# A change to a kernel

A Trainium2 kernel in raw Bass. Each change is traced through the code before it is run; then its result is given, and at the end why.

## The inputs

From the reference program:

~~~python
kernel_name = 'mk_adj_resnorm_d1_adj_r2_98479e'
_drawn_inputs = setup_inputs
def setup_inputs(seed: int=0):
    np.random.seed(seed)
    _w = jnp.asarray
    def _rec_inputs():
        import jax
        import jax.numpy as jnp
        _gk = jax.random.key(seed)
        x = 7.22e-05 + 1 * jax.random.normal(jax.random.fold_in(_gk, 1), (128, 64, 256), jnp.float32)
        _a = jax.random.bernoulli(jax.random.fold_in(_gk, 2), 0.125, (64, 64))
        adj = _a.astype(jnp.int32)
        return (x, adj)
    x, adj = _rec_inputs()
    def _L0_gnn_setup():
        import jax, jax.numpy as jnp
        import numpy as np
        LEAKY_ALPHA = 0.01
        NEG_INF = -1000000000.0
        LN_EPS = 1e-05
        def _gat_heads(x, adj, W, a):
            O = W.shape[-1]
            Wh = jnp.einsum('bnf,hfo->bhno', x, W)
            f1 = jnp.einsum('bhno,ho->bhn', Wh, a[:, :O])
            f2 = jnp.einsum('bhno,ho->bhn', Wh, a[:, O:])
            e = f1[:, :, :, None] + f2[:, :, None, :]
            e = jnp.where(e > 0, e, LEAKY_ALPHA * e)
            e = jnp.where(adj[None, None] > 0, e, NEG_INF)
            attn = jax.nn.softmax(e, axis=-1)
            return jnp.einsum('bhnm,bhmo->bhno', attn, Wh)
        key = jax.random.key(seed)
        ks = jax.random.split(key, 10)
        B, N, F_in, F_hid, H, F_out, D_ff = (8, 1024, 256, 256, 4, 256, 256)
        s = 0.05
        return {'enc_inputs': jax.random.normal(ks[0], (B, N, F_in), jnp.float32), 'adj': jax.random.randint(ks[1], (N, N), 0, 2, jnp.int32), 'W_heads': jax.random.normal(ks[2], (H, F_in, F_hid), jnp.float32) * s, 'a_heads': jax.random.normal(ks[3], (H, 2 * F_hid), jnp.float32) * s, 'W_out': jax.random.normal(ks[4], (H * F_hid, F_out), jnp.float32) * s, 'a_out': jax.random.normal(ks[5], (2 * F_out,), jnp.float32) * s, 'w1': jax.random.normal(ks[6], (F_out, D_ff), jnp.float32) * s, 'b1': jnp.zeros((D_ff,), jnp.float32), 'w2': jax.random.normal(ks[7], (D_ff, F_out), jnp.float32) * s, 'b2': jnp.zeros((F_out,), jnp.float32), 'ln_gamma': jnp.ones((F_out,), jnp.float32), 'ln_beta': jnp.zeros((F_out,), jnp.float32)}
    _L0_gnn_all = _L0_gnn_setup()
    _L0_gnn_in = {k: v for k, v in _L0_gnn_all.items() if k in ('W_heads', 'a_heads', 'W_out', 'a_out', 'w1', 'b1', 'w2', 'b2', 'ln_gamma', 'ln_beta')}
    del _L0_gnn_all
    return {'x': x, 'adj': adj, 'L0_gnn_W_heads': _L0_gnn_in['W_heads'], 'L0_gnn_a_heads': _L0_gnn_in['a_heads'], 'L0_gnn_W_out': _L0_gnn_in['W_out'], 'L0_gnn_a_out': _L0_gnn_in['a_out'], 'L0_gnn_w1': _L0_gnn_in['w1'], 'L0_gnn_b1': _L0_gnn_in['b1'], 'L0_gnn_w2': _L0_gnn_in['w2'], 'L0_gnn_b2': _L0_gnn_in['b2'], 'L0_gnn_ln_gamma': _L0_gnn_in['ln_gamma'], 'L0_gnn_ln_beta': _L0_gnn_in['ln_beta']}
def setup_inputs(seed=0):
    import zlib
    import numpy as np
    out = dict(_drawn_inputs(seed))
    spreads = {'L0_gnn_b1': (0.0, 0.1),
     'L0_gnn_b2': (0.0, 0.1),
     'L0_gnn_ln_gamma': (1.0, 0.2),
     'L0_gnn_ln_beta': (0.0, 0.1)}
    factors = {}
    for name, (base, spread) in spreads.items():
        noise = np.random.default_rng([zlib.crc32(name.encode()), seed]).standard_normal(out[name].shape)
        drawn = base * np.exp(spread * noise) if base else spread * noise
        out[name] = jnp.asarray(drawn.astype(out[name].dtype))
    for name, factor in factors.items():
        out[name] = (out[name] * factor).astype(out[name].dtype)
    return out
~~~

## The kernel

This version passes the check below. Parts that the changes do not touch are left out, as marked.

~~~python
from contextlib import ExitStack
import numpy as np
import concourse.bass as bass
from concourse import mybir
F32 = mybir.dt.float32
F32R = mybir.dt.float32r
BF16 = mybir.dt.bfloat16
I32 = mybir.dt.int32
ALU = mybir.AluOpType
ACT = mybir.ActivationFunctionType
X = mybir.AxisListType.X
P = 128
T = 4
BIG = float(2.0 ** 100)
ALPHA = 0.01
EPS = 1e-5
def build(nc, x, adj, W_heads, a_heads, W_out, a_out, w1, b1, w2, b2, ln_gamma, ln_beta, out):
    B, N, F = x.shape
    HD, _, O = W_heads.shape
    FT, OT = F // P, O // P
    KT = HD * OT
    GROUPS = B * N // (P * T)
    ROWS = P * T
    WC = O + 2
# ... lines 25 to 30 stand in the diff
        def sb(name, shape, dt=F32):
            return ctx.enter_context(nc.sbuf_tensor(name, [P] + shape, dt))[:]
        def sem(name):
            return ctx.enter_context(nc.semaphore(name))
        ident = sb("ident", [P])
# ... lines 36 to 42 stand in the diff
        mask_b = sb("mask_b", [2, HD, N], BF16)
        half = sb("half", [T])
        W_hi, W_lo = sb("W_hi", [FT, HD, O], F32R), sb("W_lo", [FT, HD, O], F32R)
        Wo_hi, Wo_lo = sb("Wo_hi", [KT, WC], F32R), sb("Wo_lo", [KT, WC], F32R)
        w1_hi, w1_lo = sb("w1_hi", [OT, O], F32R), sb("w1_lo", [OT, O], F32R)
        w2_hi, w2_lo = sb("w2_hi", [OT, O], F32R), sb("w2_lo", [OT, O], F32R)
        score_w = sb("score_w", [FT, 2, HD])
# ... lines 50 to 63 stand in the diff
        h_full = [h_work[:, i * OT * ROWS:(i + 1) * OT * ROWS].rearrange("p (o n) -> p o n", o=OT) for i in range(2)]
# ... lines 65 to 77 stand in the diff
        spare = sb("spare", [1])
        st1, mv1 = sb("st1", [T, 6]), sb("mv1", [T, 2])
# ... lines 80 to 111 stand in the diff
        h_min = sem("h_min")
        hh_done, hl_done = sem("hh_done"), sem("hl_done")
        w_done, w_hi_s, w_lo_s = sem("w_done"), sem("w_hi_s"), sem("w_lo_s")
        g12_out, diag2_ready = sem("g12_out"), sem("diag2_ready")
        s2_done, sm2, exp2 = sem("s2_done"), sem("sm2"), sem("exp2")
        pt2_done, pt2_hi, pt2_lo = sem("pt2_done"), sem("pt2_hi"), sem("pt2_lo")
        o_done, o_expd, o_min, o_elu = sem("o_done"), sem("o_expd"), sem("o_min"), sem("o_elu")
        oh_done, ol_done = sem("oh_done"), sem("ol_done")
        h1_done, h1_relu = sem("h1_done"), sem("h1_relu")
        h1h_done, h1l_done = sem("h1h_done"), sem("h1l_done")
        ff_done = sem("ff_done")
        ln1, ln1_pow, ln1_norm = sem("ln1"), sem("ln1_pow"), sem("ln1_norm")
        xr_loaded, resid = sem("xr_loaded"), sem("resid")
        ln2, ln2_pow, ln2_norm = sem("ln2"), sem("ln2_pow"), sem("ln2_norm")
# ... lines 126 to 178 stand in the diff
                load_xr(p - 1)
            periods(sp, period)
            sp.wait_ge(stored, 16 * GROUPS)
        @block.gpsimd
        def _(pool):
            g_ = nc.gpsimd
            g_.memset(ident, 0.0).then_inc(s_const, 1)
            pool.wait_ge(s_const, 1)
# ... lines 187 to 217 stand in the diff
                if h == 0 and later(g):
                    pool.wait_ge(w_done, 2 * g)
                pool.wait_ge(h_elu, 4 * g + h + 1)
                pool.wait_ge(hh_done, 4 * g + h + 1)
                g_.tensor_sub(h_lo[:, h], h_full[h % 2], h_hi[:, h].bitcast(F32)).then_inc(hl_done, 1)
            def o_low(g):
# ... lines 224 to 229 left out
                g_.tensor_sub(o_lo, o_full, o_hi.bitcast(F32)).then_inc(ol_done, 1)
            def inverse_root(g, ln, mv_eps, rs, done):
# ... lines 232 to 234 left out
                g_.tensor_tensor(rs, mv_eps, half, ALU.pow).then_inc(done, 1)
            def residual(g):
                if not has(g):
                    return
                pool.wait_ge(xr_loaded, 16 * (g + 1))
                g_.tensor_add(xr, xr, beta_sb.unsqueeze(1).broadcast_to([P, T, O])).then_inc(resid, 1)
# ... lines 241 to 288 stand in the diff
                act.wait_ge(sm2, 9 * g + 6)
                s_.activation(e2, e2, ACT.Exp).then_inc(exp2, 1)
            def pt_high(g, u):
                if not has(g):
                    return
                act.wait_ge(pt_done, 2 * g + u + 1)
                if u == 0 and later(g):
                    act.wait_ge(y_done, 4 * g)
                copy(att1T_hi[:, 2 * u:2 * u + 2].rearrange("p t h n -> p t (h n)"), light[u]).then_inc(pt_hi, 1)
            def y_high(g, t):
                if not has(g):
                    return
                act.wait_ge(y_done, 4 * g + t + 1)
                if t == 0 and later(g):
                    act.wait_ge(h_done, 4 * g)
                copy(Y_hi[:, :, :, t].rearrange("p f h n -> p (f h) n"),
                     heavy[t % 2].rearrange("p f (h n) -> p (f h) n", n=P)).then_inc(y_hi, 1)
            def h_exps(g, h):
# ... lines 307 to 311 left out
                s_.activation(h_full[h % 2], heavy[h % 2], ACT.Exp).then_inc(h_expd, 1)
            def h_high(g, h):
# ... lines 314 to 318 left out
                copy(h_hi[:, h], h_full[h % 2]).then_inc(hh_done, 1)
# ... lines 320 to 333 left out
            def o_exps(g):
# ... lines 335 to 337 left out
                if later(g):
                    act.wait_ge(ol_done, g)
                s_.activation(o_full, light[1], ACT.Exp).then_inc(o_expd, 1)
            def o_high(g):
# ... lines 342 to 346 left out
                copy(o_hi, o_full).then_inc(oh_done, 1)
            def h1_act(g):
# ... lines 349 to 354 left out
                s_.activation(h1_full[:, 1], light[1][:, 1], ACT.Relu, bias=b1_sb[:, 1:2]).then_inc(h1_relu, 1)
# ... lines 356 to 358 left out
                copy(h1_hi, h1_full).then_inc(h1h_done, 1)
            def norm(dst, src, rs, nm, done):
                for t in range(T):
                    last = s_.activation(dst[:, t], src[:, t], ACT.Identity, bias=nm[:, t:t + 1], scale=rs[:, t:t + 1])
                last.then_inc(done, 1)
            def norm_1(g):
# ... lines 365 to 367 left out
                if later(g):
                    act.wait_ge(resid, 3 * g)
                norm(yn, tiles(light[1], O), rs1, nm1, ln1_norm)
            def norm_2(g):
# ... lines 372 to 378 stand in the diff
                h_high(p, 0)
                h_exps(p, 1)
                exp_2(p - 1)
# ... lines 382 to 390 left out
                h_high(p, 3)
                y_high(p + 1, 1)
                o_exps(p - 1)
# ... lines 394 to 403 stand in the diff
        @block.vector
        def _(dve):
            v_ = nc.vector
            setup = [0]
            def link(ins):
                setup[0] += 1
                ins.then_inc(s_setup, 1)
# ... lines 411 to 459 stand in the diff
                    dve.wait_ge(read, g)
                J = e.shape[1]
                own_b = own.unsqueeze(2).broadcast_to([P, J, N])
                v_.reduce_max(mx, psum, axis=X).then_inc(sm, 1)
# ... lines 464 to 467 left out
                v_.scalar_tensor_tensor(e, e, ALPHA, e, ALU.mult, ALU.max).then_inc(sm, 1)
                dve.wait_ge(sm, 9 * g + 3)
                v_.scalar_tensor_tensor(ml, mx, ALPHA, mx, ALU.mult, ALU.max).then_inc(sm, 1)
                dve.wait_ge(sm, 9 * g + 5)
                v_.tensor_sub(e, e, ml.unsqueeze(2).broadcast_to([P, J, N])).then_inc(sm, 1)
            def softmax(g, exp, sm, e, z, att, transposed, n):
                dve.wait_ge(exp, g + 1)
                J = e.shape[1]
                v_.reduce_sum(z, e, axis=X).then_inc(sm, 1)
                dve.wait_ge(sm, 9 * g + 7)
                v_.reciprocal(z, z).then_inc(sm, 1)
# ... lines 479 to 487 stand in the diff
            def row(ap):
                return ap.rearrange("p t h -> p (t h)")
            def scores_1(g):
                if has(g):
                    scores(g, s_done, sm1, tiles(light[0], HD * N).rearrange("p t (h m) -> p (t h) m", m=N),
# ... lines 493 to 499 stand in the diff
                           g12[:, :, 0:1].rearrange("p t c -> p (t c)"), e2, mx2, ml2, exp2)
            def softmax_2(g):
                if has(g):
                    softmax(g, exp2, sm2, e2, z2, att2, pt2_done, 1)
            def pt_low(g, u):
# ... lines 505 to 507 left out
                if u == 0 and later(g):
                    dve.wait_ge(y_done, 4 * g)
                hi, lo = ((a[:, 2 * u:2 * u + 2].rearrange("p t h n -> p t (h n)")) for a in (att1T_hi, att1T_lo))
                v_.tensor_sub(lo, light[u], hi.bitcast(F32)).then_inc(pt_lo, 1)
            def y_low(g, t):
# ... lines 513 to 517 left out
                hi, lo = (a[:, :, :, t].rearrange("p f h n -> p (f h) n") for a in (Y_hi, Y_lo))
                v_.tensor_sub(lo, heavy[t % 2].rearrange("p f (h n) -> p (f h) n", n=P), hi.bitcast(F32)
                              ).then_inc(y_lo, 1)
            def h_finish(g, h):
# ... lines 522 to 525 left out
                v_.tensor_scalar(full, full, 1.0, -1.0, ALU.min, ALU.add).then_inc(h_min, 1)
                dve.wait_ge(h_min, 4 * g + h + 1)
                v_.tensor_max(full, heavy[h % 2], full).then_inc(h_elu, 1)
            def w_low(g, u):
                if not has(g):
                    return
                dve.wait_ge(w_hi_s, 2 * g + u + 1)
                if u == 0 and later(g):
# ... lines 534 to 542 stand in the diff
                dve.wait_ge(pt2_hi, g + 1)
                if later(g):
                    dve.wait_ge(o_done, g)
                v_.tensor_sub(att2T_lo.rearrange("p t n -> p (t n)"), light[1][:, 0],
                              att2T_hi.rearrange("p t n -> p (t n)").bitcast(F32)).then_inc(pt2_lo, 1)
            def o_finish(g):
# ... lines 549 to 551 left out
                v_.tensor_scalar(o_full, o_full, 1.0, -1.0, ALU.min, ALU.add).then_inc(o_min, 1)
                dve.wait_ge(o_min, g + 1)
                v_.tensor_max(o_full, light[1], o_full).then_inc(o_elu, 1)
            def h1_low(g):
# ... lines 556 to 560 left out
                v_.tensor_sub(h1_lo, h1_full, h1_hi.bitcast(F32)).then_inc(h1l_done, 1)
            def stats(g, ln, src, st, mv, ve):
                for t in range(T):
                    last = v_.bn_stats(st[:, t], src[:, t])
                last.then_inc(ln, 1)
                dve.wait_ge(ln, 4 * g + 1)
                v_.memset(spare, 0.0)
                for t in range(T):
                    last = v_.bn_aggr(mv[:, t], st[:, t])
                last.then_inc(ln, 1)
                dve.wait_ge(ln, 4 * g + 2)
                v_.tensor_scalar(ve.unsqueeze(2), mv[:, :, 1:2], EPS, None, ALU.add).then_inc(ln, 1)
# ... lines 573 to 576 left out
            def stats_1(g):
                if has(g):
# ... lines 579 to 581 left out
                    stats(g, ln1, tiles(light[1], O), st1, mv1, ve1)
# ... lines 583 to 585 left out
            def stats_2(g):
                if has(g):
# ... lines 588 to 594 stand in the diff
            def period(p):
                shift_1(p - 2)
# ... lines 597 to 611 left out
                scores_1(p + 2)
                w_low(p, 0)
                softmax_1(p + 2)
                h1_low(p - 1)
                stats_2(p - 2)
# ... lines 617 to 623 stand in the diff
            def three(out_, pairs, first=True, last=True):
                n = len(pairs)
                for i, ((ahi, alo), (bhi, blo)) in enumerate(pairs):
                    mm(out_, ahi, bhi, start=first and i == 0, stop=False)
                    mm(out_, ahi, blo, start=False, stop=False)
                    ins = mm(out_, alo, bhi, start=False, stop=last and i == n - 1)
                return ins
            pe.wait_ge(s_front, 1)
# ... lines 632 to 648 stand in the diff
                                 score_w[:, ft].rearrange("p w h -> p (w h)"), start=ft == 0, stop=ft == FT - 1)
                ins.then_inc(f_done, 1)
# ... lines 651 to 679 stand in the diff
                        pe.wait_ge(h_elu, 4 * (g - 1) + 3 + t)
# ... lines 681 to 689 stand in the diff
                    return
                if h == 0:
# ... lines 692 to 698 stand in the diff
                    o = slice(ot * P, (ot + 1) * P)
                    ins = three(heavy[h % 2][:, ot],
                                [((W_hi[:, ft, h, o], W_lo[:, ft, h, o]),
                                  (Y_hi[:, ft, h].rearrange("p t n -> p (t n)"), Y_lo[:, ft, h].rearrange("p t n -> p (t n)")))
                                 for ft in range(FT)])
                ins.then_inc(h_done, 1)
            def project(g, u):
# ... lines 706 to 713 left out
                for t in range(2 * u, 2 * u + 2):
                    n = slice(t * P, (t + 1) * P)
                    ins = three(heavy[u][:, t - 2 * u, 0:WC],
                                [((h_hi[:, k // OT, k % OT, n], h_lo[:, k // OT, k % OT, n]), (Wo_hi[:, k], Wo_lo[:, k]))
                                 for k in range(KT)])
                ins.then_inc(w_done, 1)
# ... lines 720 to 731 stand in the diff
                    return
                pe.wait_ge(sm2, 9 * g + 9)
                if has(g + 2):
                    pe.wait_ge(pt_lo, 2 * (g + 2) + 2)
                elif later(g):
                    pe.wait_ge(ln1_norm, g)
                for t in range(T):
                    ins = nc.tensor.transpose(light[1][:, 0, t * P:(t + 1) * P], att2[:, t], ident)
                ins.then_inc(pt2_done, 1)
            def attend_2(g):
# ... lines 742 to 745 left out
                for t in range(T):
                    n = slice(t * P, (t + 1) * P)
                    for ot in range(OT):
                        o = slice(ot * P, (ot + 1) * P)
                        ins = three(light[1][:, ot, n], [((wh_hi[:, t, o], wh_lo[:, t, o]), (att2T_hi[:, t], att2T_lo[:, t]))])
                ins.then_inc(o_done, 1)
            def ffn_in(g):
                if not has(g):
                    return
                pe.wait_ge(ol_done, g + 1)
                for ft in range(OT):
                    f = slice(ft * P, (ft + 1) * P)
                    ins = three(light[1][:, ft], [((w1_hi[:, ot, f], w1_lo[:, ot, f]), (o_hi[:, ot], o_lo[:, ot]))
                                                  for ot in range(OT)])
                ins.then_inc(h1_done, 1)
            def ffn_out(g):
# ... lines 762 to 764 left out
                ps = tiles(light[1], O)
                for t in range(T):
                    n = slice(t * P, (t + 1) * P)
                    mm(ps[:, t], ones_b, b2_rows, start=True, stop=False)
                    three(ps[:, t], [((h1_hi[:, ft, n], h1_lo[:, ft, n]), (w2_hi[:, ft], w2_lo[:, ft])) for ft in range(OT)],
                          first=False, last=False)
                    for ot in range(OT):
                        o = slice(ot * P, (ot + 1) * P)
                        mm(ps[:, t, o], o_hi[:, ot, n], ident_r, start=False, stop=False)
                        ins = mm(ps[:, t, o], o_lo[:, ot, n], ident_r, start=False, stop=ot == OT - 1)
# ... lines 775 to 781 stand in the diff
                head(p, 2)
                att_transpose(p + 1, 0)
# ... lines 784 to 801 left out
def kernel(**inputs):
# ... lines 803 to 812 left out
    shape = inputs["x"].shape
# ... lines 814 to 816 left out
~~~

## The check

Each version is built for the chip and then run in the instruction-level simulator with its race detector on. The run must end, and the outputs must be finite and agree with the reference within bounds. A version can fail by a data race, a semaphore race, a deadlock, NaN or inf, wrong values, a read of memory that it has not written, or a refusal by the build. The simulator fills memory that was never written with NaN and refuses most reads of bytes that still belong to an earlier tile. The race detector takes semaphore waits and drains, with what follows from them, as order. Queue order serves between TensorE's matmuls and transposes, except in the row-tile case below; on another engine it does not order a compute instruction's write after an earlier compute instruction's read, whatever the distance. It also counts as data races, when nothing orders them, two engines on one PSUM bank and 32-partition quadrant, reads included; two matmuls from different row tiles of one tiling mode into one bank and quadrant; and two Pool instructions in which different Q7 cores both read or both write the same 16 partitions, the cores being counted from each operand's start partition. A wait on an engine's compute instruction covers its earlier compute instructions. Most reads of SBUF or PSUM bytes last written under another tensor's name are refused, padding included.

## Change 1, to the kernel above

~~~diff
--- before.py
+++ after.py
@@ -25,6 +25,8 @@
     assert N * 2 == P and F == O == 256 and HD == 4
     x_rows = x.rearrange("b n f -> (b n) f")
     out_rows = out.rearrange("b n f -> (b n) f")
+    def graphs(g):
+        return x[bass.ds(g * 2 * T, 2 * T)].rearrange("b m f -> m b f")
     def rows(ap, g):
         return ap[bass.ds(g * ROWS, ROWS), :].rearrange("(t p) f -> p t f", p=P)
     with ExitStack() as ctx:
@@ -36,7 +38,7 @@
         ident_r = sb("ident_r", [P], F32R)
         ident_b = sb("ident_b", [P], BF16)
         ident64 = sb("ident64", [N])
-        block_ones = sb("block_ones", [P])
+        block_ones = sb("block_ones", [P], F32R)
         ones_b = sb("ones_b", [P], BF16)
         adj_sb = sb("adj_sb", [N], I32)
         mask64 = sb("mask64", [N])
@@ -50,14 +52,16 @@
         b1_sb = sb("b1_sb", [OT])
         b2_rows = sb("b2_rows", [O], BF16)
         gamma_sb, beta_sb = sb("gamma_sb", [O]), sb("beta_sb", [O])
-        x_sb = sb("x_sb", [T, F])
-        x_hi, x_lo = sb("x_hi", [T, F], F32R), sb("x_lo", [T, F], F32R)
+        x_sb = sb("x_sb", [2 * T, F])
+        x_split = sb("x_split", [2 * T, F], F32R)
         f12 = sb("f12", [2, T, HD])
-        score_work = sb("score_work", [2, T * HD * N])
-        diag, e1 = (score_work[:, i].rearrange("p (t h m) -> p t h m", t=T, h=HD) for i in range(2))
-        xT = score_work[:, 1].rearrange("p (f n) -> p f n", f=FT)
+        f2_hi, f2_lo = sb("f2_hi", [T, HD], F32R), sb("f2_lo", [T, HD])
+        diag = sb("diag", [2, T, HD, N], F32R)
+        score_work = sb("score_work", [3, T * HD * N])
+        e1 = score_work[:, 0].rearrange("p (t h m) -> p t h m", t=T, h=HD)
+        att1 = score_work[:, 1:3].rearrange("p i k -> p (i k)").rearrange("p (t h d m) -> p t h d m", t=T, h=HD, d=2)
+        xT = score_work[:, 0].rearrange("p (f n) -> p f n", f=FT)
         mx1, ml1, z1 = sb("mx1", [T, HD]), sb("ml1", [T, HD]), sb("z1", [T, HD])
-        att1 = sb("att1", [T, HD, P])
         att1T_hi, att1T_lo = sb("att1T_hi", [T, HD, P], F32R), sb("att1T_lo", [T, HD, P], F32R)
         Y_hi, Y_lo = sb("Y_hi", [FT, HD, T, P], F32R), sb("Y_lo", [FT, HD, T, P], F32R)
         h_work = sb("h_work", [max(2 * OT * ROWS, KT * WC)])
@@ -65,13 +69,14 @@
         h_hi, h_lo = sb("h_hi", [HD, OT, ROWS], F32R), sb("h_lo", [HD, OT, ROWS], F32R)
         wh_hi, wh_lo = sb("wh_hi", [T, O], F32R), sb("wh_lo", [T, O], F32R)
         g12 = sb("g12", [T, 2])
-        diag2 = sb("diag2", [T, N])
-        e2 = sb("e2", [T, N])
+        g2_hi, g2_lo = sb("g2_hi", [T], F32R), sb("g2_lo", [T])
+        diag2 = diag.rearrange("p i t h m -> p (i t h m)")[:, 0:2 * T * N].rearrange("p (i t m) -> p i t m", i=2, t=T)
+        e2 = score_work[:, 0, 0:T * N].rearrange("p (t m) -> p t m", m=N)
         mx2, ml2, z2 = sb("mx2", [T]), sb("ml2", [T]), sb("z2", [T])
         att2 = sb("att2", [T, P])
         att2T_hi, att2T_lo = sb("att2T_hi", [T, P], F32R), sb("att2T_lo", [T, P], F32R)
-        o_work = sb("o_work", [2, OT, ROWS])
-        o_full, h1_full = o_work[:, 0], o_work[:, 1]
+        o_full = sb("o_full", [OT, ROWS])
+        h1_full = o_full
         o_hi, o_lo = sb("o_hi", [OT, ROWS], F32R), sb("o_lo", [OT, ROWS], F32R)
         h1_hi, h1_lo = (a.rearrange("p t h n -> p (t h n)")[:, 0:OT * ROWS].rearrange("p (o n) -> p o n", o=OT)
                         for a in (att1T_hi, att1T_lo))
@@ -80,32 +85,36 @@
         rs1, nm1, ve1 = sb("rs1", [T]), sb("nm1", [T]), sb("ve1", [T])
         st2, mv2 = sb("st2", [T, 6]), sb("mv2", [T, 2])
         rs2, nm2, ve2 = sb("rs2", [T]), sb("nm2", [T]), sb("ve2", [T])
-        tail_work = sb("tail_work", [2, T, O])
-        yn, res = tail_work[:, 0], tail_work[:, 1]
+        yn = sb("yn", [T, O])
         xr = sb("xr", [T, F])
-        a_sb = score_work.rearrange("p i (h w o) -> p (i h) w o", w=2, o=O)
-        Wh_raw = o_work.rearrange("p a o n -> p (a o n)").rearrange("p (t h o) -> p t h o", t=FT, h=HD)
+        a_sb = score_work[:, 0:2].rearrange("p i (h w o) -> p (i h) w o", w=2, o=O)
+        Wh_raw = [yn, o_full.rearrange("p o n -> p (o n)").rearrange("p (h o) -> p h o", h=HD)]
         Wo_raw = h_work[:, 0:KT * WC].rearrange("p (k c) -> p k c", c=WC)
-        prod = res
         w12_raw = yn.rearrange("p (i k) o -> p i k o", i=2)
         ao_sb, b2_sb, b2_r = xr[:, 0:2], xr[:, 2], xr[:, 3]
-        b2_p = res.rearrange("p t o -> p (t o)").bitcast(BF16)[:, 0:3 * O].rearrange("p (i o) -> p i o", i=3)
+        b2_p = sb("b2_p", [O], BF16)
         heavy = [ctx.enter_context(nc.psum_tensor(f"heavy{i}", [P, 2, 512], F32))[:] for i in range(2)]
         light = [ctx.enter_context(nc.psum_tensor(f"light{i}", [P, 2, 512], F32))[:] for i in range(2)]
+        product = [heavy[i // 4].rearrange("p b (c o) -> p (b c) o", o=O)[:, i % 4] for i in range(8)]
         def tiles(ap, c):
             return ap.rearrange("p b (u c) -> p (b u) c", c=c)
-        s_load = sem("s_load")
+        s_load_front, s_load = sem("s_load_front"), sem("s_load")
+        s_load_w12 = sem("s_load_w12")
+        s_adj = sem("s_adj")
         s_const = sem("s_const")
         s_setup = sem("s_setup")
+        s_front = sem("s_front")
+        s_wo = sem("s_wo")
+        s_wcopy = sem("s_wcopy")
         s_weights = sem("s_weights")
-        s_front = sem("s_front")
-        s_wcopy = sem("s_wcopy")
+        s_b2 = sem("s_b2")
         x_loaded = sem("x_loaded")
-        xh_done, x_split = sem("xh_done"), sem("x_split")
+        xh_done, xs_done = sem("xh_done"), sem("xs_done")
         xt_done, xt_out = sem("xt_done"), sem("xt_out")
         f_done, f_out = sem("f_done"), sem("f_out")
         diag_ready = sem("diag_ready")
         s_done, sm1, exp1 = sem("s_done"), sem("sm1"), sem("exp1")
+        att_twice = sem("att_twice")
         pt_done, pt_hi, pt_lo = sem("pt_done"), sem("pt_hi"), sem("pt_lo")
         y_done, y_hi, y_lo = sem("y_done"), sem("y_hi"), sem("y_lo")
         h_done, h_expd, h_elu = sem("h_done"), sem("h_expd"), sem("h_elu")
@@ -126,53 +135,54 @@
         stored = sem("stored")
         block = ctx.enter_context(nc.Block())
         LAST = GROUPS - 1
-        LOADS = 0
         def has(g):
             return not isinstance(g, int) or 0 <= g <= LAST
         def later(g):
             return not isinstance(g, int) or g > 0
-        def periods(eng, period):
-            for p in range(-2, 3):
+        def periods(eng, period, first=-2):
+            for p in range(first, 3):
                 period(p)
             with eng.Fori(3, GROUPS - 2) as p:
                 period(p)
             for p in range(GROUPS - 2, GROUPS + 2):
                 period(p)
-        N_LOADS = 13
         @block.sync
         def _(sp):
-            sp.dma_start(a_sb, a_heads.rearrange("h (w o) -> h w o", w=2).partition_broadcast(P)).then_inc(s_load, 16)
+            sp.dma_start(a_sb, a_heads.rearrange("h (w o) -> h w o", w=2).partition_broadcast(P)).then_inc(s_load_front, 16)
             for ft in range(FT):
-                sp.dma_start(Wh_raw[:, ft], W_heads[:, ft * P:(ft + 1) * P, :].rearrange("h p o -> p h o")).then_inc(s_load, 16)
+                sp.dma_start(Wh_raw[ft], W_heads[:, ft * P:(ft + 1) * P, :].rearrange("h p o -> p h o")).then_inc(s_load_front, 16)
+            for d in range(2):
+                sp.dma_start(x_sb[d * N:(d + 1) * N], graphs(0)).then_inc(x_loaded, 16)
             for b in range(2):
-                sp.dma_start(adj_sb[b * N:(b + 1) * N], adj).then_inc(s_load, 16)
+                sp.dma_start(adj_sb[b * N:(b + 1) * N], adj).then_inc(s_adj, 16)
             sp.dma_start(ao_sb, a_out.rearrange("(w o) -> w o", w=2).partition_broadcast(P)).then_inc(s_load, 16)
             sp.dma_start(Wo_raw[:, :, 0:O], W_out.rearrange("(k p) o -> p k o", p=P)).then_inc(s_load, 16)
-            for i, w in enumerate((w1, w2)):
-                sp.dma_start(w12_raw[:, i], w.rearrange("(k p) o -> p k o", p=P)).then_inc(s_load, 16)
             sp.dma_start(b1_sb, b1.rearrange("(t p) -> p t", p=P), allow_slow_non_contiguous=True).then_inc(s_load, 16)
             for dst, src in ((b2_sb, b2), (gamma_sb, ln_gamma), (beta_sb, ln_beta)):
                 sp.dma_start(dst, src.partition_broadcast(P)).then_inc(s_load, 16)
+            sp.wait_ge(s_weights, 2)
+            for i, w in enumerate((w1, w2)):
+                sp.dma_start(w12_raw[:, i], w.rearrange("(k p) o -> p k o", p=P)).then_inc(s_load_w12, 16)
             def load_x(g):
-                if not has(g):
-                    return
-                if later(g):
-                    sp.wait_ge(x_split, g)
-                    sp.wait_ge(xt_done, g)
-                sp.dma_start(x_sb, rows(x_rows, g)).then_inc(x_loaded, 16)
+                if not has(g) or (isinstance(g, int) and g == 0):
+                    return
+                sp.wait_ge(xs_done, g)
+                sp.wait_ge(xt_done, g)
+                for d in range(2):
+                    sp.dma_start(x_sb[d * N:(d + 1) * N], graphs(g)).then_inc(x_loaded, 16)
             def load_xr(g):
                 if not has(g):
                     return
                 if later(g):
-                    sp.wait_ge(resid, 3 * g)
+                    sp.wait_ge(stored, 16 * g)
                 else:
-                    sp.wait_ge(s_weights, 1)
+                    sp.wait_ge(s_b2, 1)
                 sp.dma_start(xr, rows(x_rows, g)).then_inc(xr_loaded, 16)
             def store(g):
                 if not has(g):
                     return
                 sp.wait_ge(ln2_norm, g + 1)
-                sp.dma_start(rows(out_rows, g), res).then_inc(stored, 16)
+                sp.dma_start(rows(out_rows, g), xr).then_inc(stored, 16)
             def period(p):
                 load_x(p + 2)
                 store(p - 2)
@@ -187,31 +197,42 @@
             g_.affine_select(out=ident, in_=ident, compare_op=ALU.not_equal, fill=1.0, base=0,
                              pattern=[[-1, P]], channel_multiplier=1).then_inc(s_const, 1)
             pool.wait_ge(s_front, 1)
+            def low_part(lo, raw, hi, n):
+                pool.wait_ge(s_wcopy, n)
+                g_.tensor_sub(lo, raw, hi.bitcast(F32)).then_inc(s_weights, 1)
             def split_x(g):
                 if not has(g):
                     return
-                if later(g):
-                    pool.wait_ge(y_done, 4 * g)
                 pool.wait_ge(xh_done, g + 1)
-                g_.tensor_sub(x_lo, x_sb, x_hi.bitcast(F32)).then_inc(x_split, 1)
+                if has(g - 3):
+                    pool.wait_ge(ol_done, g - 2)
+                elif has(g - 2) or g > 0:
+                    pool.wait_ge(diag_ready, 2 * (g + 1))
+                else:
+                    pool.wait_ge(s_weights, 2)
+                s = slice(N, P)
+                g_.tensor_sub(x_split[s], x_sb[s], x_split[s].bitcast(F32)).then_inc(xs_done, 1)
+                pool.wait_ge(xs_done, g + 1)
             def spread_f2(g):
                 if not has(g):
                     return
-                pool.wait_ge(f_out, g + 1)
                 if later(g):
                     pool.wait_ge(s_done, g)
-                g_.tensor_mul(diag.rearrange("p t h m -> p (t h) m"),
-                              ident64.unsqueeze(1).broadcast_to([P, T * HD, N]),
-                              f12[:, 1].rearrange("p t h -> p (t h)").unsqueeze(2).broadcast_to([P, T * HD, N])
-                              ).then_inc(diag_ready, 1)
+                for i, f2 in enumerate((f2_hi.bitcast(F32), f2_lo)):
+                    pool.wait_ge(f_out, 3 * g + 2 + i)
+                    g_.tensor_mul(diag[:, i].rearrange("p t h m -> p (t h) m"),
+                                  ident64.unsqueeze(1).broadcast_to([P, T * HD, N]),
+                                  f2.rearrange("p t h -> p (t h)").unsqueeze(2).broadcast_to([P, T * HD, N])
+                                  ).then_inc(diag_ready, 1)
             def spread_g2(g):
                 if not has(g):
                     return
-                pool.wait_ge(g12_out, 2 * (g + 1))
                 if later(g):
                     pool.wait_ge(s2_done, g)
-                g_.tensor_mul(diag2, ident64.unsqueeze(1).broadcast_to([P, T, N]),
-                              g12[:, :, 1:2].broadcast_to([P, T, N])).then_inc(diag2_ready, 1)
+                for i, g2 in enumerate((g2_hi.bitcast(F32), g2_lo)):
+                    pool.wait_ge(g12_out, 4 * g + 3 + i)
+                    g_.tensor_mul(diag2[:, i], ident64.unsqueeze(1).broadcast_to([P, T, N]),
+                                  g2.unsqueeze(2).broadcast_to([P, T, N])).then_inc(diag2_ready, 1)
             def h_low(g, h):
                 if not has(g):
                     return
@@ -241,48 +262,61 @@
                 pool.wait_ge(ln1_norm, g + 1)
                 g_.tensor_mul(yn, yn, gamma_sb.unsqueeze(1).broadcast_to([P, T, O])).then_inc(resid, 1)
                 pool.wait_ge(resid, 3 * g + 2)
-                if later(g):
-                    pool.wait_ge(stored, 16 * g)
-                g_.tensor_add(res, yn, xr).then_inc(resid, 1)
+                g_.tensor_add(xr, yn, xr).then_inc(resid, 1)
             def period(p):
                 for h in range(HD):
                     h_low(p, h)
                 spread_f2(p + 2)
                 o_low(p - 1)
-                split_x(p + 2)
+                if isinstance(p, int) and p == -2:
+                    low_part(w1_lo, w12_raw[:, 0], w1_hi, 3)
+                    low_part(w2_lo, w12_raw[:, 1], w2_hi, 4)
+                    low_part(Wo_lo, Wo_raw, Wo_hi, 5)
+                else:
+                    split_x(p + 2)
                 residual(p - 2)
                 inverse_root(p - 2, ln2, ve2, rs2, ln2_pow)
                 spread_g2(p)
                 inverse_root(p - 1, ln1, ve1, rs1, ln1_pow)
+            for ft in range(FT):
+                low_part(W_lo[:, ft], Wh_raw[ft], W_hi[:, ft], ft + 1)
+            split_x(0)
             periods(pool, period)
         @block.scalar
         def _(act):
             s_ = nc.scalar
             def copy(dst, src):
                 return s_.activation(dst, src, ACT.Copy)
-            act.wait_ge(s_load, 16 * N_LOADS)
-            copy(W_hi, Wh_raw).then_inc(s_wcopy, 1)
-            copy(w1_hi, w12_raw[:, 0]).then_inc(s_wcopy, 1)
-            copy(w2_hi, w12_raw[:, 1]).then_inc(s_wcopy, 1)
+            act.wait_ge(s_load_front, 16 * 3)
+            for ft in range(FT):
+                copy(W_hi[:, ft], Wh_raw[ft]).then_inc(s_wcopy, 1)
             def x_high(g):
                 if not has(g):
                     return
                 if later(g):
                     act.wait_ge(y_done, 4 * g)
-                act.wait_ge(x_loaded, 16 * (g + 1))
-                copy(x_hi, x_sb).then_inc(xh_done, 1)
+                act.wait_ge(x_loaded, 32 * (g + 1))
+                copy(x_split, x_sb).then_inc(xh_done, 1)
             def xt_copy(g):
                 if not has(g):
                     return
                 act.wait_ge(xt_done, g + 1)
                 if later(g):
                     act.wait_ge(f_done, g)
+                else:
+                    act.wait_ge(s_front, 2)
                 copy(xT, light[0]).then_inc(xt_out, 1)
             def exp_1(g):
                 if not has(g):
                     return
                 act.wait_ge(sm1, 9 * g + 6)
                 s_.activation(e1, e1, ACT.Exp).then_inc(exp1, 1)
+            def repeat_att(g):
+                if not has(g):
+                    return
+                act.wait_ge(sm1, 9 * g + 9)
+                a = att1.rearrange("p t h d m -> p (t h) d m")
+                copy(a[:, :, 1], a[:, :, 0]).then_inc(att_twice, 1)
             def exp_2(g):
                 if not has(g):
                     return
@@ -372,7 +406,8 @@
                 if not has(g):
                     return
                 act.wait_ge(ln2, 4 * g + 4)
-                norm(res, res, rs2, nm2, ln2_norm)
+                norm(xr, xr, rs2, nm2, ln2_norm)
+            x_high(0)
             def period(p):
                 h_exps(p, 0)
                 norm_1(p - 2)
@@ -394,10 +429,18 @@
                 y_high(p + 1, 2)
                 o_high(p - 1)
                 y_high(p + 1, 3)
-                x_high(p + 2)
+                if isinstance(p, int) and p == -2:
+                    act.wait_ge(s_load_w12, 16 * 2)
+                    copy(w1_hi, w12_raw[:, 0]).then_inc(s_wcopy, 1)
+                    copy(w2_hi, w12_raw[:, 1]).then_inc(s_wcopy, 1)
+                    act.wait_ge(s_wo, 1)
+                    copy(Wo_hi, Wo_raw).then_inc(s_wcopy, 1)
+                else:
+                    x_high(p + 2)
                 w_high(p, 0)
                 exp_1(p + 2)
                 h1_act(p - 1)
+                repeat_att(p + 2)
                 w_high(p, 1)
                 norm_2(p - 2)
             periods(act, period)
@@ -411,49 +454,60 @@
                 dve.wait_ge(s_setup, setup[0])
             v_.memset(half, -0.5)
             v_.memset(ones_b, 1.0)
-            v_.memset(att1, 0.0)
             v_.memset(att2, 0.0)
             v_.memset(b2_rows, 0.0)
-            link(v_.memset(block_ones, 0.0))
-            v_.memset(block_ones[0:N, 0:N], 1.0)
-            v_.memset(block_ones[N:P, N:P], 1.0)
+            ones = block_ones.bitcast(F32)
+            link(v_.memset(ones, 0.0))
+            v_.memset(ones[0:N, 0:N], 1.0)
+            v_.memset(ones[N:P, N:P], 1.0)
             dve.wait_ge(s_const, 2)
-            dve.wait_ge(s_load, 16 * N_LOADS)
             v_.tensor_copy(ident_r, ident)
             v_.tensor_copy(ident_b, ident)
-            v_.tensor_scalar(mask64, adj_sb, 0.0, BIG, ALU.is_gt, ALU.mult)
-            link(v_.tensor_add(ident64, ident[:, 0:N], ident[:, N:P]))
-            v_.tensor_scalar(mask_b.rearrange("p u h m -> p (u h) m"), mask64.unsqueeze(1).broadcast_to([P, 2 * HD, N]), -BIG, None, ALU.add)
+            v_.tensor_add(ident64, ident[:, 0:N], ident[:, N:P]).then_inc(s_front, 1)
+            dve.wait_ge(s_load_front, 16 * 3)
             for ft in range(FT):
+                for h in range(HD):
+                    for w in range(2):
+                        last = v_.tensor_tensor_reduce(out=product[2 * h + w], in0=Wh_raw[ft][:, h], in1=a_sb[:, h, w],
+                                                       scale=1.0, scalar=0.0, op0=ALU.mult, op1=ALU.add,
+                                                       accum_out=score_w[:, ft, w, h:h + 1])
+                if ft == 0:
+                    link(last)
+            last.then_inc(s_front, 1)
+            def mask():
+                dve.wait_ge(s_adj, 16 * 2)
+                link(v_.tensor_scalar(mask64, adj_sb, 0.0, BIG, ALU.is_gt, ALU.mult))
+                v_.tensor_scalar(mask_b.rearrange("p u h m -> p (u h) m"), mask64.unsqueeze(1).broadcast_to([P, 2 * HD, N]),
+                                 -BIG, None, ALU.add).then_inc(s_front, 1)
+            def score_columns():
+                dve.wait_ge(s_load, 16 * 6)
                 for w in range(2):
-                    link(v_.tensor_mul(prod, Wh_raw[:, ft], a_sb[:, :, w]))
-                    link(v_.reduce_sum(score_w[:, ft, w], prod, axis=X))
-            v_.engine_nop().then_inc(s_front, 1)
-            for w in range(2):
-                for k in range(0, KT, T):
-                    link(v_.tensor_mul(prod, Wo_raw[:, k:k + T, 0:O], ao_sb[:, w:w + 1].broadcast_to([P, T, O])))
-                    link(v_.reduce_sum(Wo_raw[:, k:k + T, O + w:O + w + 1].rearrange("p k c -> p (k c)"), prod, axis=X))
-            link(v_.tensor_copy(Wo_hi, Wo_raw))
-            v_.tensor_sub(Wo_lo, Wo_raw, Wo_hi.bitcast(F32))
-            link(v_.tensor_copy(b2_p[:, 0], b2_sb))
-            link(v_.tensor_sub(b2_r, b2_sb, b2_p[:, 0]))
-            link(v_.tensor_copy(b2_p[:, 1], b2_r))
-            link(v_.tensor_sub(b2_r, b2_r, b2_p[:, 1]))
-            link(v_.tensor_copy(b2_p[:, 2], b2_r))
-            for i in range(3):
-                v_.tensor_copy(b2_rows[32 * i:32 * i + 1], b2_p[32 * i:32 * i + 1, i])
-            dve.wait_ge(s_wcopy, 3)
-            v_.tensor_sub(W_lo, Wh_raw, W_hi.bitcast(F32))
-            v_.tensor_sub(w1_lo, w12_raw[:, 0], w1_hi.bitcast(F32))
-            v_.tensor_sub(w2_lo, w12_raw[:, 1], w2_hi.bitcast(F32)).then_inc(s_weights, 1)
+                    for k in range(KT):
+                        last = v_.tensor_tensor_reduce(out=product[k], in0=Wo_raw[:, k, 0:O], in1=ao_sb[:, w], scale=1.0,
+                                                       scalar=0.0, op0=ALU.mult, op1=ALU.add,
+                                                       accum_out=Wo_raw[:, k, O + w:O + w + 1])
+                    if w == 0:
+                        link(last)
+                last.then_inc(s_wo, 1)
+            def b2_parts():
+                for i in range(3):
+                    link(v_.tensor_copy(b2_p, b2_r if i else b2_sb))
+                    last = v_.tensor_copy(b2_rows[32 * i:32 * i + 1], b2_p[32 * i:32 * i + 1])
+                    if i < 2:
+                        link(v_.tensor_sub(b2_r, b2_r if i else b2_sb, b2_p))
+                last.then_inc(s_b2, 1)
             def f_copy(g):
                 if not has(g):
                     return
                 dve.wait_ge(f_done, g + 1)
                 if later(g):
-                    dve.wait_ge(diag_ready, g)
+                    dve.wait_ge(diag_ready, 2 * g)
                 v_.tensor_copy(f12, light[0][:, 0, 0:T * 2 * HD].rearrange("p (t w h) -> p w t h", w=2, h=HD)
                                ).then_inc(f_out, 1)
+                dve.wait_ge(f_out, 3 * g + 1)
+                v_.tensor_copy(f2_hi, f12[:, 1]).then_inc(f_out, 1)
+                dve.wait_ge(f_out, 3 * g + 2)
+                v_.tensor_sub(f2_lo, f12[:, 1], f2_hi.bitcast(F32)).then_inc(f_out, 1)
             def scores(g, done, sm, psum, own, e, mx, ml, read):
                 dve.wait_ge(done, g + 1)
                 if later(g):
@@ -479,9 +533,10 @@
                 dve.wait_ge(sm, 9 * g + 8)
                 if later(g):
                     dve.wait_ge(transposed, n * g)
-                for b in range(2):
-                    s = slice(b * N, (b + 1) * N)
-                    last = v_.tensor_mul(att[s, :, s], e[s], z[s].unsqueeze(2).broadcast_to([N, J, N]))
+                halves = [(slice(0, P), slice(0, N))] if att.shape[2] == N else \
+                    [(slice(b * N, (b + 1) * N),) * 2 for b in range(2)]
+                for s, c in halves:
+                    last = v_.tensor_mul(att[s, :, c], e[s], z[s].unsqueeze(2).broadcast_to([s.stop - s.start, J, N]))
                 last.then_inc(sm, 1)
             def flat(ap):
                 return ap.rearrange("p t h m -> p (t h) m")
@@ -493,7 +548,7 @@
                            row(f12[:, 0]), flat(e1), row(mx1), row(ml1), exp1)
             def softmax_1(g):
                 if has(g):
-                    softmax(g, exp1, sm1, flat(e1), row(z1), flat(att1), pt_done, 2)
+                    softmax(g, exp1, sm1, flat(e1), row(z1), att1.rearrange("p t h d m -> p (t h) d m")[:, :, 0], pt_done, 2)
             def scores_2(g):
                 if has(g):
                     scores(g, s2_done, sm2, light[0][:, 0, 0:T * N].rearrange("p (t m) -> p t m", m=N),
@@ -534,9 +589,15 @@
                     dve.wait_ge(o_done, g)
                 t = slice(2 * u, 2 * u + 2)
                 v_.tensor_sub(wh_lo[:, t], heavy[u][:, :, 0:O], wh_hi[:, t].bitcast(F32)).then_inc(w_lo_s, 1)
-                if u == 0 and later(g):
-                    dve.wait_ge(diag2_ready, g)
                 v_.tensor_copy(g12[:, t], heavy[u][:, :, O:WC]).then_inc(g12_out, 1)
+                if u == 1:
+                    g2 = g12[:, :, 1:2].rearrange("p t c -> p (t c)")
+                    if later(g):
+                        dve.wait_ge(diag2_ready, 2 * g)
+                    dve.wait_ge(g12_out, 4 * g + 2)
+                    v_.tensor_copy(g2_hi, g2).then_inc(g12_out, 1)
+                    dve.wait_ge(g12_out, 4 * g + 3)
+                    v_.tensor_sub(g2_lo, g2, g2_hi.bitcast(F32)).then_inc(g12_out, 1)
             def pt2_low(g):
                 if not has(g):
                     return
@@ -588,7 +649,7 @@
                     dve.wait_ge(resid, 3 * g + 3)
                     if later(g):
                         dve.wait_ge(ln2_norm, g)
-                    stats(g, ln2, res, st2, mv2, ve2)
+                    stats(g, ln2, xr, st2, mv2, ve2)
             def shift_2(g):
                 if has(g):
                     shift(g, ln2, ln2_pow, mv2, rs2, nm2)
@@ -617,7 +678,13 @@
                 w_low(p, 1)
                 shift_2(p - 2)
                 stats_1(p - 1)
-            periods(dve, period)
+            mask()
+            f_copy(0)
+            score_columns()
+            scores_1(0)
+            b2_parts()
+            softmax_1(0)
+            periods(dve, period, first=-1)
         @block.tensor
         def _(pe):
             mm = nc.tensor.matmul
@@ -632,17 +699,21 @@
             def x_transpose(g):
                 if not has(g):
                     return
-                pe.wait_ge(x_loaded, 16 * (g + 1))
+                pe.wait_ge(x_loaded, 32 * (g + 1))
                 if has(g - 1):
                     pe.wait_ge(pt_lo, 2 * (g - 1) + 1)
-                for t in range(T):
+                mm(light[0][:, 0, 0:2], ident_b, ident_b[:, 0:2], start=True, stop=True)
+                for b in range(2 * T):
                     for ft in range(FT):
-                        ins = nc.tensor.transpose(light[0][:, ft, t * P:(t + 1) * P], x_sb[:, t, ft * P:(ft + 1) * P], ident)
+                        ins = nc.tensor.transpose(light[0][:, ft, b * N:(b + 1) * N], x_sb[0:N, b, ft * P:(ft + 1) * P],
+                                                  ident[0:N, 0:N])
                 ins.then_inc(xt_done, 1)
             def score_terms(g):
                 if not has(g):
                     return
                 pe.wait_ge(xt_out, g + 1)
+                if not later(g):
+                    pe.wait_ge(s_front, 2)
                 for t in range(T):
                     for ft in range(FT):
                         ins = mm(light[0][:, 0, t * 2 * HD:(t + 1) * 2 * HD], xT[:, ft, t * P:(t + 1) * P],
@@ -651,29 +722,33 @@
             def score_spread(g):
                 if not has(g):
                     return
-                pe.wait_ge(diag_ready, g + 1)
+                if not later(g):
+                    pe.wait_ge(s_front, 3)
+                pe.wait_ge(diag_ready, 2 * (g + 1))
                 for u in range(2):
                     mm(light[0][:, u], ident_b, mask_b.rearrange("p u h m -> p (u h m)"), start=True, stop=False)
-                    ins = mm(light[0][:, u], block_ones, diag[:, 2 * u:2 * u + 2].rearrange("p t h m -> p (t h m)"),
-                             start=False, stop=True)
+                    for i in range(2):
+                        ins = mm(light[0][:, u], block_ones, diag[:, i, 2 * u:2 * u + 2].rearrange("p t h m -> p (t h m)"),
+                                 start=False, stop=i == 1)
                 ins.then_inc(s_done, 1)
             def att_transpose(g, u):
                 if not has(g):
                     return
                 if u == 0:
-                    pe.wait_ge(sm1, 9 * g + 9)
+                    pe.wait_ge(att_twice, g + 1)
                     if has(g - 2):
                         pe.wait_ge(sm2, 9 * (g - 2) + 2)
                 elif has(g - 3):
                     pe.wait_ge(ln1_norm, g - 2)
                 for t in range(2 * u, 2 * u + 2):
                     for h in range(HD):
-                        ins = nc.tensor.transpose(light[u][:, t - 2 * u, h * P:(h + 1) * P], att1[:, t, h], ident)
+                        twice = att1[:, t, h].rearrange("p d m -> p (d m)")
+                        ins = nc.tensor.transpose(light[u][:, t - 2 * u, h * P:(h + 1) * P], twice, ident)
                 ins.then_inc(pt_done, 1)
             def attend(g, t):
                 if not has(g):
                     return
-                pe.wait_ge(x_split, g + 1)
+                pe.wait_ge(xs_done, g + 1)
                 pe.wait_ge(pt_lo, 2 * g + t // 2 + 1)
                 if t < 2:
                     if has(g - 1):
@@ -681,9 +756,12 @@
                 else:
                     pe.wait_ge(y_lo, 4 * g + t - 1)
                 for ft in range(FT):
-                    f = slice(ft * P, (ft + 1) * P)
-                    ins = three(heavy[t % 2][:, ft], [((x_hi[:, t, f], x_lo[:, t, f]),
-                                (att1T_hi[:, t].rearrange("p h n -> p (h n)"), att1T_lo[:, t].rearrange("p h n -> p (h n)")))])
+                    for b in range(2):
+                        n = slice(b * N, (b + 1) * N)
+                        ps = heavy[t % 2][:, ft].rearrange("p (h n) -> p h n", n=P)[:, :, n]
+                        xs = x_split[:, 2 * t + b, ft * P:(ft + 1) * P]
+                        mm(ps, xs, att1T_hi[:, t, :, n], start=True, stop=False)
+                        ins = mm(ps, xs, att1T_lo[:, t, :, n], start=False, stop=True)
                 ins.then_inc(y_done, 1)
             def head(g, h):
                 if not has(g):
@@ -692,7 +770,7 @@
                     pe.wait_ge(y_lo, 4 * g + 4)
                 if h < 2:
                     if has(g - 1):
-                        pe.wait_ge(g12_out, 2 * (g - 1) + h + 1)
+                        pe.wait_ge(g12_out, 4 * (g - 1) + h + 1)
                 else:
                     pe.wait_ge(h_elu, 4 * g + h - 1)
                 for ot in range(OT):
@@ -720,12 +798,13 @@
             def score_spread_2(g):
                 if not has(g):
                     return
-                pe.wait_ge(diag2_ready, g + 1)
+                pe.wait_ge(diag2_ready, 2 * (g + 1))
                 if has(g + 2):
                     pe.wait_ge(sm1, 9 * (g + 2) + 2)
                 ps = light[0][:, 0, 0:T * N]
                 mm(ps, ident_b, mask_b[:, 0].rearrange("p h m -> p (h m)"), start=True, stop=False)
-                ins = mm(ps, block_ones, diag2.rearrange("p t m -> p (t m)"), start=False, stop=True)
+                for i in range(2):
+                    ins = mm(ps, block_ones, diag2[:, i].rearrange("p t m -> p (t m)"), start=False, stop=i == 1)
                 ins.then_inc(s2_done, 1)
             def att2_transpose(g):
                 if not has(g):
@@ -775,7 +854,9 @@
                 ins.then_inc(ff_done, 1)
             def period(p):
                 if isinstance(p, int) and p == 0:
-                    pe.wait_ge(s_weights, 1)
+                    pe.wait_ge(s_weights, 5)
+                if isinstance(p, int) and p == 1:
+                    pe.wait_ge(s_b2, 1)
                 head(p, 0)
                 score_spread_2(p - 1)
                 head(p, 1)
~~~

### Trace

1. Hunks in order.
   - `graphs(g)`: DRAM view of 8 graphs, node-major.
   - `block_ones` becomes F32R.
   - `x_sb` becomes [8, F]. `x_split` replaces `x_hi`/`x_lo`. `f2_hi/lo` are new, `diag` gets its own F32R buffer, and `score_work` has 3 slots holding e1/xT/att1.
   - `g2_hi/lo` are new, `diag2` aliases `diag`, `e2` aliases slot 0, and `h1_full` aliases `o_full`.
   - `res` is gone (now `xr`). `Wh_raw` is the list [yn, o_full view], `w12_raw` is a view of `yn`, and `product` is eight 256-column PSUM pieces.
   - Semaphores are split: `s_load_front`, `s_load`, `s_load_w12`, `s_adj`, `s_wo`, `s_b2`, `xs_done`, `att_twice`.
   - SP: front loads, then a wait on `s_weights` 2, then the w1/w2 loads; load_x, load_xr and store change.
   - Pool: `low_part`, `split_x`, and both spreads in hi/lo parts; the residual goes into `xr`.
   - ACT: per-ft W_hi copies, `repeat_att`, norm_2 on `xr`, and late w1/w2/Wo copies.
   - DVE: setup by `tensor_tensor_reduce`, mask, score_columns, b2_parts; f_copy, softmax and w_low change.
   - PE: 64-row transposes, two-part spreads, two-half attend, new counts.

2. Space. `x_sb` adds 4 KiB, `diag` as its own buffer 8 and `score_work` 4. Removed: `att1` 8, `diag2`/`e2` 2, half of `o_work` 4, half of `tail_work` 4. The net change is about -2 KiB, plus 0.5 KiB for `b2_p` and small tiles. Space closes.

3. Does the attend arithmetic hold? `x_sb` partitions 0-63 and 64-127 both hold node m of graph b. `x_split` gets hi(x) everywhere, then Pool writes x - hi into 64-127. `att1` is [(b n), t, h, d, m] with d=1 copied from d=0, so its transpose has rows (d m) and columns (b n). `mm(ps, xs, att1T_hi[:, t, :, n])` contracts 128 rows to hi·att + lo·att, and the second matmul adds the low part of att. Each b writes 4×64 columns of bank ft. The b=1 `start=True` clears the bank's written bits, but b=0's group has already ended, and the Trainium skill's PSUM page says only bits are cleared, not data. The values close.

4. Transposes: `x_sb[0:N, b, 128 columns]` gives [128, 64] at columns b*64, so 8×64 = 512 fills one bank. Column 128t + 64b' + m is row (2t+b')*64+m of the group, which matches `rows`. Row tile 0 is used throughout. This closes.

5. Pool half-partition instruction: cores are counted from the start partition, so `x_split[64:128]` conflicts with full-width neighbours unless it is ordered. Before it:
   - g=0 waits `s_weights` 2.
   - g=1 and g=2 wait `diag_ready` 4 and 6, the spread_f2 just issued.
   - g=3 waits `ol_done` 1 (o_low(0)), and g=15 waits 13 (o_low(12)).
   
   After it comes `pool.wait_ge(xs_done, g + 1)`. Both sides are ordered.

6. Can `diag2` overwrite `diag` while PE reads it? spread_g2(p) needs `g12_out` 4p+3. DVE issues that after scores_1(p+2), which waits `s_done` p+3, so the diag reads have finished. In reverse, spread_f2(p+3) follows h_low(p+1, 3), which waits `hh_done`. That copy needs head(p+1, 3), which PE issues after score_spread_2(p). The alias closes on what is printed.

7. Counts. `g12_out` gets 4 per group: two halves, then g2_hi (3), then g2_lo (4). Spread waits are 4g+3 and 4g+4, and head waits 4(g-1)+h+1. `f_out` gets 3 per group and spread waits are 3g+2 and 3g+3. `x_loaded` gets two DMAs, 32 per group. `s_weights` gets 2 + 3 = 5. `s_load` has six DMAs (ao, Wo, b1, b2, gamma, beta), and the wait is 16*6. All agree.

8. Setup aliasing, slot by slot. Who reads `yn` as `Wh_raw[0]`? Three engines do:
   - ACT: `copy(W_hi[:, ft], Wh_raw[ft])`.
   - Pool: `low_part(W_lo[:, ft], Wh_raw[ft], ...)`.
   - DVE: eight `tensor_tensor_reduce(... in0=Wh_raw[ft][:, h] ...)` at ft=0.
   
   The next writer is SP's DMA pair into `w12_raw`, a view of all of `yn`, behind `sp.wait_ge(s_weights, 2)` only.

9. What does `s_weights` 2 cover? Pool increments it after its second `low_part`, whose waits are `s_wcopy` 1 and 2. ACT increments `s_wcopy` after waiting only on `s_load_front` 48. Pool's only tie to DVE before that is `pool.wait_ge(s_front, 1)`. The first `s_front` increment now sits on `v_.tensor_add(ident64, ...)`, issued before `dve.wait_ge(s_load_front, 16 * 3)` and so before all the reduces.

10. Could another chain carry the order? The ft=0 reduces finish at the `link(last)` increment of `s_setup`, which only DVE awaits. The ft=1 ones end at `s_front` 2, awaited by ACT in xt_copy(0) and by PE in score_terms(0). ACT's xt_copy comes after its two W_hi copies, so it is not behind `s_wcopy` 2. SP has no other wait before the w1/w2 DMAs; its earlier DMAs are unconditional. Nothing orders the DVE reads of `yn` before the DMA write. Before the change all these loads had separate places, and Pool passed `s_front` 1 only after the products.

11. Is the overlap of bytes real? `w12_raw[:, 0]` is `yn[:, 0:2]` and `w12_raw[:, 1]` is `yn[:, 2:4]`. DVE reads `yn[:, h]` for h = 0..3. Every byte is shared. The Trainium skill's architecture page says engines run in parallel and synchronize only through semaphores, so timing cannot serve as order even if DVE usually finishes first.

12. Remaining overlays. `a_sb` covers slots 0-1; xt_copy(0) waits `s_front` 2 before writing slot 0, and att1's first writer is DVE itself after later links. `o_full`'s later writer o_exps is far downstream. `xr` is reloaded after `s_b2`, whose increment follows the score columns on DVE. `product` pieces reused between ft=0, ft=1, w=0 and w=1 are separated by links, the mask64 link included. PE's first heavy writes come after `s_weights` or the score chain; att_transpose(0) follows softmax_1(0), issued after score_columns. These close. The position of xt_copy in ACT's period is in left-out lines, so freedom from deadlock there rests on unseen order.

13. Weighing: the arithmetic, counts and space hold. The w1/w2 loads into `yn` are unordered against DVE's eight ft=0 reads of `Wh_raw[0]`, on every schedule as the race detector counts order. They come early in setup, ahead of any output. The forecast is a data race on `yn`.

Verdict before the run: it fails with a data race (chance of passing: 7 in 100).

### Result

The version failed with a data race.

~~~text
RaceCondition: Single-core race (core 0)
WRITE(yn) without proper synchronization with prior op READ(yn) which is DVE instruction #13, but this WRITE is only synchronized with DVE instructions through #10. The current op is SDMA packets on HWDGE queue of SP (qSPDynamicHW) engines 0,1,2,3,4,5,6,7,8,9,10,11,12,13,14,15 (#13 on engine 0).
Prior Instruction I-1013 : DVE TENSOR_TENSOR_REDUCE out=[dt.float32@heavy0_set+256:[[1024, 128], [1, 256]], dt.float32@score_w_set+4:[[16, 128], [1, 1]]] in=[dt.float32@yn_set:[[1024, 128], [1, 256]], dt.float32@score_work_set+256:[[3072, 128], [1, 256]], 0, 1] isa_opcode=174 verify=True op_name=TENSOR_TENSOR_REDUCE rd1_en=True subdim=0 shape=CustomDveShape.TTSS imm2=0.0 row=1 perf_max=0 stateful=False 
Current Instruction I-66 :  SP DMACopy wait:S[s_weights]>=2 out=[dt.float32@yn_set:[[1024, 128], [256, 2], [1, 256]]] in=[dt.float32@in_L0_gnn_w1_set:[[256, 128], [32768, 2], [1, 256]]] queue=qSPDynamicHW mode=Copy oob_is_err=True cce_op=AluOpType.bypass single_packet=False ant_dge_precooked=True  update:S[s_load_w12]+=16
~~~

## Trying a fix

Steps 8 to 10 found this. I-1013, DVE #13, is the ft=0, h=0, w=1 reduce reading `yn`; I-66 is the w1 load, synchronized only through DVE #10. SP must itself await the second `s_front` increment, on the last reduce; holding Pool there would delay unrelated work.

~~~diff
--- before.py
+++ after.py
@@ -162,4 +162,5 @@
                 sp.dma_start(dst, src.partition_broadcast(P)).then_inc(s_load, 16)
             sp.wait_ge(s_weights, 2)
+            sp.wait_ge(s_front, 2)
             for i, w in enumerate((w1, w2)):
                 sp.dma_start(w12_raw[:, i], w.rearrange("(k p) o -> p k o", p=P)).then_inc(s_load_w12, 16)
~~~

The second `s_front` increment follows all sixteen reduces, so both w1/w2 loads come after every DVE read of `yn`; `s_weights` 2 still covers ACT and Pool. The reduces need only loads SP has already issued, so no cycle arises, and the third increment follows a link. No space or count changes. The main risk is a hidden second fault, most likely where `e2`, `e1` and `xT` now share slot 0, whose period order is partly left out. Chance of passing: 77 in 100.

The patched version passed the check.

The run confirms that this order passes the check; the patched version was not run on a chip. The wait cures the fault. It also puts the w1/w2 loads, and all that SP issues after them, behind the eight ft=1 reduces, which do not read `yn`.

"must itself await" is too strong: `pool.wait_ge(s_front, 2)` before `low_part` would also serve. "need only loads" omits `dve.wait_ge(s_const, 2)`, which Pool satisfies before its `s_front` wait.

## Why change 1 failed

The check's own description and the message decide: a write to bytes that another engine reads needs a chain of waits or drains back to the last read. Before the change no chain was needed here, since `Wh_raw` lay in `o_work` and `w12_raw` in `yn`. A chip could read w1 or w2 in place of W_heads and spoil `score_w`; the harm depends on timing and was not run.

The trace in hindsight. The forecast was right, and steps 8 to 10 decided it. Recounted, these hold: net space is +16 - 18 = -2 KiB before `b2_p` and the small tiles, `s_weights` totals 2 + 3 = 5, `s_load` has six DMAs, and g=15 waits `ol_done` 13.

Step 12 closed `o_full` only with "far downstream", which names no line, and admitted that the place of `xt_copy` in ACT's period is left out. The pass of the patched version settles these doubts for the check only.

To carry over. When a buffer is newly overlaid on another, or an increment that guards one is moved earlier, list every engine that reads the old contents. Then trace the overwriting instruction's waits back to each reader's last read, not just to the engines that the semaphore counts.
